# Reordering the late-phase SBUF buffers that share space with the early-phase buffers

A Trainium2 kernel in raw Bass, reviewed for correctness before it was run.

## The reference

~~~python
import numpy as np
import jax
import jax.numpy as jnp
def _softmax(x, axis=-1):
    return jax.nn.softmax(x, axis=axis)
def _gelu(x):
    return jax.nn.gelu(x, approximate=True)
def _silu(x):
    return jax.nn.silu(x)
def _sigmoid(x):
    return jax.nn.sigmoid(x)
def _layernorm(x, axis=-1, eps=1e-05):
    m = jnp.mean(x, axis=axis, keepdims=True)
    v = jnp.var(x, axis=axis, keepdims=True)
    return (x - m) / jnp.sqrt(v + eps)
def _scatter_add(tgt, idx, src, axis=0):
    return tgt.at[idx].add(src)
def _segment_sum(src, seg, n):
    return jax.ops.segment_sum(src, seg, n)
kernel_name = 'mk_adaln_d1_jaxref_r2_60d3a0'
def setup_inputs(seed: int=0):
    np.random.seed(seed)
    _w = jnp.asarray
    def _L0_attn_setup():
        import jax, jax.numpy as jnp
        import numpy as np
        EMBED_DIM = 512
        NUM_HEADS = 16
        HEAD_DIM = EMBED_DIM // NUM_HEADS
        def _feature_map(x):
            return jax.nn.elu(x) + 1.0
        def _split_heads(x, bsz, seq_len):
            return x.reshape(bsz, seq_len, NUM_HEADS, HEAD_DIM).transpose(0, 2, 1, 3)
        key = jax.random.key(seed)
        ks = jax.random.split(key, 9)
        s = 0.02
        E = EMBED_DIM
        return {'hidden_states': jax.random.normal(ks[0], (4, 2048, E), dtype=jnp.float32), 'Wq': jax.random.normal(ks[1], (E, E), dtype=jnp.float32) * s, 'bq': jnp.zeros((E,), dtype=jnp.float32), 'Wk': jax.random.normal(ks[2], (E, E), dtype=jnp.float32) * s, 'bk': jnp.zeros((E,), dtype=jnp.float32), 'Wv': jax.random.normal(ks[3], (E, E), dtype=jnp.float32) * s, 'bv': jnp.zeros((E,), dtype=jnp.float32), 'Wo': jax.random.normal(ks[4], (E, E), dtype=jnp.float32) * s, 'bo': jnp.zeros((E,), dtype=jnp.float32)}
    _L0_attn_in = _L0_attn_setup()
    def _L0_ffn_setup():
        import jax, jax.numpy as jnp
        import numpy as np
        B, S, H, DV = (4, 2048, 512, 512)
        E, INNER, P, K = (8, 32, 8, 2)
        def _ln(v, g, b, eps=1e-05):
            m = jnp.mean(v, axis=-1, keepdims=True)
            var = jnp.var(v, axis=-1, keepdims=True)
            return (v - m) * jax.lax.rsqrt(var + eps) * g + b
        key = jax.random.key(seed)
        ks = jax.random.split(key, 8)
        sc = lambda d: 1.0 / np.sqrt(d)
        return {'x': jax.random.normal(ks[0], (B, S, H), jnp.float32), 'Wv': jax.random.normal(ks[1], (DV, H), jnp.float32) * sc(H), 'bv': jnp.zeros((DV,), jnp.float32), 'Wg': jax.random.normal(ks[2], (E, DV), jnp.float32) * sc(DV), 'bg': jnp.zeros((E,), jnp.float32), 'Wp': jax.random.normal(ks[3], (E, P, DV), jnp.float32) * sc(DV), 'alpha': jnp.zeros((), jnp.float32), 'g_r': jnp.ones((E,), jnp.float32), 'b_r': jnp.zeros((E,), jnp.float32), 'g_c': jnp.ones((E,), jnp.float32), 'b_c': jnp.zeros((E,), jnp.float32), 'W1': jax.random.normal(ks[4], (E, INNER, DV), jnp.float32) * sc(DV), 'b1': jnp.zeros((E, INNER), jnp.float32), 'W2': jax.random.normal(ks[5], (E, DV, INNER), jnp.float32) * sc(INNER), 'b2': jnp.zeros((E, DV), jnp.float32)}
    _L0_ffn_in = _L0_ffn_setup()
    _L0_c = _w((lambda *s: np.random.randn(*s).astype(np.float32) * 0.05)(1, 512))
    _L0_wmod = _w((lambda *s: np.random.randn(*s).astype(np.float32) * 0.05)(512, 6 * 512) * 512 ** (-0.5))
    _d = {'L0_attn_hidden_states': _L0_attn_in['hidden_states'], 'L0_attn_Wq': _L0_attn_in['Wq'], 'L0_attn_bq': _L0_attn_in['bq'], 'L0_attn_Wk': _L0_attn_in['Wk'], 'L0_attn_bk': _L0_attn_in['bk'], 'L0_attn_Wv': _L0_attn_in['Wv'], 'L0_attn_bv': _L0_attn_in['bv'], 'L0_attn_Wo': _L0_attn_in['Wo'], 'L0_attn_bo': _L0_attn_in['bo'], 'L0_ffn_Wv': _L0_ffn_in['Wv'], 'L0_ffn_bv': _L0_ffn_in['bv'], 'L0_ffn_Wg': _L0_ffn_in['Wg'], 'L0_ffn_bg': _L0_ffn_in['bg'], 'L0_ffn_Wp': _L0_ffn_in['Wp'], 'L0_ffn_alpha': _L0_ffn_in['alpha'], 'L0_ffn_g_r': _L0_ffn_in['g_r'], 'L0_ffn_b_r': _L0_ffn_in['b_r'], 'L0_ffn_g_c': _L0_ffn_in['g_c'], 'L0_ffn_b_c': _L0_ffn_in['b_c'], 'L0_ffn_W1': _L0_ffn_in['W1'], 'L0_ffn_b1': _L0_ffn_in['b1'], 'L0_ffn_W2': _L0_ffn_in['W2'], 'L0_ffn_b2': _L0_ffn_in['b2'], 'L0_c': _L0_c, 'L0_wmod': _L0_wmod}
    _x0 = _d['L0_attn_hidden_states']
    _d['L0_attn_hidden_states'] = jax.random.normal(jax.random.fold_in(jax.random.key(seed), 1), (1, 8192, 512), dtype=_x0.dtype)
    del _x0
    return _d
def reference(L0_attn_hidden_states, L0_attn_Wq, L0_attn_bq, L0_attn_Wk, L0_attn_bk, L0_attn_Wv, L0_attn_bv, L0_attn_Wo, L0_attn_bo, L0_ffn_Wv, L0_ffn_bv, L0_ffn_Wg, L0_ffn_bg, L0_ffn_Wp, L0_ffn_alpha, L0_ffn_g_r, L0_ffn_b_r, L0_ffn_g_c, L0_ffn_b_c, L0_ffn_W1, L0_ffn_b1, L0_ffn_W2, L0_ffn_b2, L0_c, L0_wmod):
    def _L0_attn_ref(hidden_states, Wq, bq, Wk, bk, Wv, bv, Wo, bo):
        import jax, jax.numpy as jnp
        import numpy as np
        EMBED_DIM = 512
        NUM_HEADS = 16
        HEAD_DIM = EMBED_DIM // NUM_HEADS
        def _feature_map(x):
            return jax.nn.elu(x) + 1.0
        def _split_heads(x, bsz, seq_len):
            return x.reshape(bsz, seq_len, NUM_HEADS, HEAD_DIM).transpose(0, 2, 1, 3)
        bsz, tgt_len, _ = hidden_states.shape
        q = _feature_map(hidden_states @ Wq.T + bq)
        k = _feature_map(hidden_states @ Wk.T + bk)
        v = hidden_states @ Wv.T + bv
        q = _split_heads(q, bsz, tgt_len)
        k = _split_heads(k, bsz, tgt_len)
        v = _split_heads(v, bsz, tgt_len)
        KV = jnp.einsum('bhsd,bhsm->bhmd', k, v)
        Z = 1.0 / (jnp.einsum('bhsd,bhd->bhs', q, k.sum(axis=2)) + 1e-06)
        attn = jnp.einsum('bhsd,bhmd,bhs->bshm', q, KV, Z)
        attn = attn.reshape(bsz, tgt_len, EMBED_DIM)
        return attn @ Wo.T + bo
    def _L0_ffn_ref(x, Wv, bv, Wg, bg, Wp, alpha, g_r, b_r, g_c, b_c, W1, b1, W2, b2):
        import jax, jax.numpy as jnp
        import numpy as np
        B, S, H, DV = (4, 2048, 512, 512)
        E, INNER, P, K = (8, 32, 8, 2)
        def _ln(v, g, b, eps=1e-05):
            m = jnp.mean(v, axis=-1, keepdims=True)
            var = jnp.var(v, axis=-1, keepdims=True)
            return (v - m) * jax.lax.rsqrt(var + eps) * g + b
        V = jnp.einsum('bsh,dh->bsd', x, Wv) + bv
        Vf = V.reshape(-1, DV)
        r = Vf @ Wg.T + bg
        pv = jnp.einsum('epd,nd->nep', Wp, Vf)
        c = jnp.sqrt(jnp.sum(pv * pv, axis=-1)) / np.sqrt(P)
        s = _ln(r, g_r, b_r) + jax.nn.sigmoid(alpha) * _ln(c, g_c, b_c)
        topv, sel = jax.lax.top_k(s, K)
        w = jax.nn.softmax(topv, axis=-1)
        delta = jnp.zeros_like(Vf)
        for e in range(E):
            h = jax.nn.silu(Vf @ W1[e].T + b1[e])
            out = h @ W2[e].T + b2[e]
            we = jnp.sum(jnp.where(sel == e, w, 0.0), axis=-1)
            delta = delta + out * we[:, None]
        return (Vf + delta).reshape(V.shape)
    x = L0_attn_hidden_states
    mod = (_silu(L0_c) @ L0_wmod).reshape(L0_c.shape[0], 6, 1, -1)
    sa, ca, ga, sb, cb, gb = (mod[:, 0], mod[:, 1], mod[:, 2], mod[:, 3], mod[:, 4], mod[:, 5])
    ga = (2 * (ga >= 0) - 1) * jnp.maximum(jnp.abs(ga), 0.25)
    gb = (2 * (gb >= 0) - 1) * jnp.maximum(jnp.abs(gb), 0.25)
    h = _layernorm(x, axis=-1) * (1 + ca) + sa
    x = x + ga * _L0_attn_ref(h, L0_attn_Wq, L0_attn_bq, L0_attn_Wk, L0_attn_bk, L0_attn_Wv, L0_attn_bv, L0_attn_Wo, L0_attn_bo)
    h = _layernorm(x, axis=-1) * (1 + cb) + sb
    x = x + gb * _L0_ffn_ref(h, L0_ffn_Wv, L0_ffn_bv, L0_ffn_Wg, L0_ffn_bg, L0_ffn_Wp, L0_ffn_alpha, L0_ffn_g_r, L0_ffn_b_r, L0_ffn_g_c, L0_ffn_b_c, L0_ffn_W1, L0_ffn_b1, L0_ffn_W2, L0_ffn_b2)
    return x
_drawn_inputs = setup_inputs
def setup_inputs(seed=0):
    import zlib
    import numpy as np
    out = dict(_drawn_inputs(seed))
    spreads = {'L0_attn_bq': (0.0, 2.0),
     'L0_attn_bk': (0.0, 2.0),
     'L0_attn_bv': (0.0, 0.56),
     'L0_attn_bo': (0.0, 0.294),
     'L0_ffn_bv': (0.0, 0.1),
     'L0_ffn_bg': (0.0, 0.404),
     'L0_ffn_g_r': (1.0, 0.548),
     'L0_ffn_b_r': (0.0, 0.344),
     'L0_ffn_g_c': (1.0, 0.6),
     'L0_ffn_b_c': (0.0, 0.485),
     'L0_ffn_b1': (0.0, 0.689),
     'L0_ffn_b2': (0.0, 0.431)}
    factors = {'L0_attn_Wq': 21.946, 'L0_attn_Wk': 8.0, 'L0_attn_Wv': 8.0, 'L0_attn_Wo': 4.293}
    for name, (base, spread) in spreads.items():
        noise = np.random.default_rng([zlib.crc32(name.encode()), seed]).standard_normal(out[name].shape)
        drawn = base * np.exp(spread * noise) if base else spread * noise
        out[name] = jnp.asarray(drawn.astype(out[name].dtype))
    for name, factor in factors.items():
        out[name] = (out[name] * factor).astype(out[name].dtype)
    return out
~~~

## The kernel before

This version failed with a data race:

~~~text
RaceCondition: Single-core race (core 0)
WRITE(ws) without proper synchronization with prior op READ(k_lo) which is PE instruction #2403, but this WRITE is only synchronized with PE instructions through #2392.
Prior Instruction I-14072 :  PE Matmult out=[dt.float32@ps_set+1536:[[4096, 128], [1, 512]]] in=[dt.float32r@k_lo_set+512:[[1024, 128], [1, 512]], dt.float32r@xn_hi_set+896:[[1024, 128], [1, 128]]] start_tensor_calc=False stop_tensor_calc=False tile_size=(128, 128) tile_position=(0, 0) 
Current Instruction I-2243 :  PL Memset out=[dt.float32@ws_set:[[128, 128], [1, 128]]] mode=Const constant=0  update:S[b_cleared]++1
~~~

Parts that the change does not touch are left out, as marked.

~~~python
from contextlib import ExitStack
import concourse.bass as bass
from concourse import mybir
ALU = mybir.AluOpType
ACT = mybir.ActivationFunctionType
AX = mybir.AxisListType
F32 = mybir.dt.float32
F32R = mybir.dt.float32r
P = 128
D = 512
KB = D // P
HEADS = 16
DH = D // HEADS
E = 8
INNER = 32
PD = 8
HID = E * INNER
PV = E * PD
C = HID + PV + E
CG = C // DH + 1
EPS = 1e-5
SMALL_LOADS = 15
WARM_UP = 10
LATE_GAP = 8192
SENTINEL = -3.0e38
TAKEN = -3.3e38
PREP = {0: ["bq", ""], 13: ["sb", ""], 17: ["gb", ""], 19: ["", "cat0"], 20: ["", "cat1"], 21: ["", "cat2"],
        22: ["", "cat3"], 24: ["", "fv0"], 25: ["u0", ""], 27: ["", "fv1"], 28: ["u1", ""], 30: ["", "fv2"], 31: ["u2", ""],
        33: ["", "fv3"], 34: ["u3", ""], 36: ["bc", ""], 38: ["", "bfv"], 40: ["", "w20"], 42: ["", "w21"],
        44: ["", "v0"], 45: ["", "v1"], 46: ["", "v2"], 47: ["", "v3"], 48: ["", "bv"], 50: ["", "ga"], 52: ["", "o0"],
        53: ["", "o1"], 54: ["", "o2"], 55: ["", "o3"]}
PREP_STEPS = 57
MOD2_LOADS = {-1: 0, 1: 1, 6: 2, 9: 3}
def f32(ap):
    return ap.bitcast(F32)
def wait_count(eng, sem, n):
    if not isinstance(n, int) or n > 0:
        eng.wait_ge(sem, n)
def sweep_tiles(step, first, last):
    for i in range(first, last + 1):
        step(i, i % 2)
def sweep_pairs(step, first, last):
    for j in range(first, last + 1):
        step(j)
def prep_job(i, n):
    return [j for j in PREP.get(i, [])[n:n + 1] if j]
def live(t, tiles):
    return not isinstance(t, int) or 0 <= t < tiles
def strided(ap, j):
    return ap.rearrange("p (i j d) -> p i j d", i=KB, j=KB)[:, :, j, :]
def landed(t, slot):
    return (t - slot) * 8 + 16
def bounced(t, slot):
    return (t - slot) * 8
def regrouped(t, slot):
    return (t - slot) * 32
def build(nc, x, Wq, bq, Wk, bk, Wv, bv, Wo, bo, fWv, fbv, Wg, bg, Wp, alpha, g_r, b_r, g_c, b_c,
          W1, b1, W2, b2, c, wmod, out):
    T = x.shape[1] // P
    assert T % 2 == 0 and T > PREP_STEPS
    J = T // 2
    xt = x.rearrange("a (t p) d -> (a t p) d", p=P)
    ot = out.rearrange("a (t p) d -> (a t p) d", p=P)
    x2_dram = nc.dram_tensor("x2_scratch", [T * P, D], F32, kind="Internal").ap()
    xn_dram = nc.dram_tensor("xn_scratch", [T * P, D], F32, kind="Internal").ap()
    q_dram = nc.dram_tensor("q_scratch", [T * P, D], F32, kind="Internal").ap()
    def rows(i):
        return bass.ds(i * P, P)
    ctx = ExitStack()
    with ctx:
        def sb(name, shape, dt=F32, stack=ctx):
            return stack.enter_context(nc.sbuf_tensor(name, shape, dt))
        def sem(name):
            return ctx.enter_context(nc.semaphore(name))
        ps = ctx.enter_context(nc.psum_tensor("ps", [P, 8, D], F32))
        ident = sb("ident", [P, P])
        headmask = sb("headmask", [P, P])
        ones = sb("ones", [P, P])
        neg_half = sb("neg_half", [P, 8])
        half = sb("half", [P, 2 * E])
        raw_v = sb("raw_v", [P, KB, D])
        bo_ga = sb("bo_ga", [P, D])
        bvp_col = sb("bvp_col", [P, KB])
        rt = sb("rt", [P, 5, E])
        al = sb("al", [P, 4])
        mod_turn = sb("mod_turn", [P, 2, P])
        mod_turn4 = sb("mod_turn4", [P, 2, P])
        ca1_col = sb("ca1_col", [P, KB])
        ca4_col = sb("ca4_col", [P, KB])
        ks_acc = sb("ks_acc", [P, D])
        c_col = sb("c_col", [P, 3, KB])
        wvT = sb("wvT", [P, KB, D])
        woT = raw_v
        sb_col = sb("sb_col", [P, KB])
        cb1_col = sb("cb1_col", [P, KB])
        small = sb("small", [P, 2])
        qf = sb("qf", [P, 2, D])
        out_t = qf
        xin = sb("xin", [P, 2, D])
        stats = sb("stats", [P, 2, 6])
        mv = sb("mv", [P, 2, 2])
        veps = sb("veps", [P, 2])
        rstd = sb("rstd", [P, 2])
        xn = sb("xn", [P, 2, D])
        first = ExitStack()
        raw_k = sb("raw_k", [P, KB, D], F32, first)
        raw_q = sb("raw_q", [P, KB, D], F32, first)
        mod1 = sb("mod1", [P, D], F32, first)
        wm_in = sb("wm_in", [P, 2, KB, D], F32, first)
        first.close()
        acc_fv = sb("acc_fv", [P, D])
        bf_row = sb("bf_row", [P, C])
        c_hi = sb("c_hi", [P, KB, C], F32R)
        c_lo = sb("c_lo", [P, KB, C], F32R)
        w2_hi = sb("w2_hi", [P, 2, D], F32R)
        w2_lo = sb("w2_lo", [P, 2, D], F32R)
        b2st = sb("b2st", [P, 2, D], F32R)
        v_hi = sb("v_hi", [P, KB, D], F32R)
        v_lo = sb("v_lo", [P, KB, D], F32R)
        xT_hi = sb("xT_hi", [P, 2, D], F32R)
        xT_lo = sb("xT_lo", [P, 2, D], F32R)
        early = ExitStack()
        wk_hi = sb("wk_hi", [P, KB, D], F32R, early)
        wk_lo = sb("wk_lo", [P, KB, D], F32R, early)
        wq_hi = sb("wq_hi", [P, KB, D], F32R, early)
        wq_lo = sb("wq_lo", [P, KB, D], F32R, early)
        k_hi = sb("k_hi", [P, 2, D], F32R, early)
        k_lo = sb("k_lo", [P, 2, D], F32R, early)
        xn_hi = sb("xn_hi", [P, 2, D], F32R, early)
        xn_lo = sb("xn_lo", [P, 2, D], F32R, early)
        raw_o = sb("raw_o", [P, KB * D], F32, early)
        raw_fv = sb("raw_fv", [P, KB, D], F32, early)
        raw_cat = sb("raw_cat", [P, CG, P], F32, early)
        raw_w2 = sb("raw_w2", [P, 2, D], F32, early)
        col_in = sb("col_in", [P, 2, P], F32, early)
        col_turn = sb("col_turn", [P, 2, P], F32, early)
        fbv_row = sb("fbv_row", [P, D], F32, early)
        b2raw = sb("b2raw", [P, D], F32, early)
        bcat = sb("bcat", [P, C], F32, early)
        acc_v = sb("acc_v", [P, D], F32, early)
        mod2 = sb("mod2", [P, 4, D], F32, early)
        wtmp = sb("wtmp", [P, 2, D], F32, early)
        catT = sb("catT", [P, KB, CG * DH], F32, early)
        acc_c = sb("acc_c", [P, C], F32, early)
        bk_row = sb("bk_row", [P, D], F32, early)
        xq = sb("xq", [P, 2, D], F32, early)
        exp_k = sb("exp_k", [P, 2, D], F32, early)
        zk = sb("zk", [P, 2, D], F32, early)
        kf = zk
        bq_row = sb("bq_row", [P, D], F32, early)
        zq = qf
        exp_q = sb("exp_q", [P, 2, D], F32, early)
        early.close()
        late = ExitStack()
        aT_hi = sb("aT_hi", [P, 2, 2 * P], F32R, late)
        wT_hi = sb("wT_hi", [P, P], F32R, late)
        aT_lo = sb("aT_lo", [P, 2, 2 * P], F32R, late)
        qT_hi = sb("qT_hi", [P, 2, D], F32R, late)
        qT_lo = sb("qT_lo", [P, 2, D], F32R, late)
        g_hi = sb("g_hi", [P, KB, D], F32R, late)
        g_lo = sb("g_lo", [P, KB, D], F32R, late)
        zf = sb("zf", [P, 2, C + E], F32, late)
        sq = sb("sq", [P, 2, PV], F32, late)
        th = sb("th", [P, 2, HID], F32, late)
        hz = sb("hz", [P, 2, HID], F32, late)
        c2 = sb("c2", [P, 2, E], F32, late)
        cn = sb("cn", [P, 2, E], F32, late)
        csum = sb("csum", [P, 2], F32, late)
        row_sum = sb("row_sum", [P, 2], F32, late)
        neg_mean = sb("neg_mean", [P, 2], F32, late)
        sq_sum = sb("sq_sum", [P, 2], F32, late)
        shift = sb("shift", [P, 2], F32, late)
        rsq = sb("rsq", [P, 2, 2, E], F32, late)
        rvar = sb("rvar", [P, 4], F32, late)
        rve = sb("rve", [P, 4], F32, late)
        rrs = sb("rrs", [P, 2, 2], F32, late)
        rcg = sb("rcg", [P, 2, 2, E], F32, late)
        s2 = sb("s2", [P, 2, 2, E], F32, late)
        s3 = sb("s3", [P, 2, E], F32, late)
        sx = sb("sx", [P, 2, 16], F32, late)
        m8 = sb("m8", [P, 2, 8], F32, late)
        top = sb("top", [P, 2, 8], F32, late)
        marked = sb("marked", [P, 2, 16], F32, late)
        sm = sb("sm", [P, 2, E], F32, late)
        ex = sb("ex", [P, 2, E], F32, late)
        wn = sb("wn", [P, 2, E], F32, late)
        wsum = sb("wsum", [P, 2], F32, late)
        winv = sb("winv", [P, 2], F32, late)
        wt = sb("wt", [P, 2, E], F32, late)
        aw = sb("aw", [P, 2, HID], F32, late)
        ws = sb("ws", [P, P], F32, late)
        den = sb("den", [P, 2, HEADS], F32, late)
        den_eps = sb("den_eps", [P, 2, HEADS], F32, late)
        zr = sb("zr", [P, 2, HEADS], F32, late)
        late_gap = sb("late_gap", [P, LATE_GAP // 4], F32, late)
        q_in = sb("q_in", [P, 4 * D], F32, late)
        xb = sb("xb", [P, 2, 2, D], F32, late)
        ks_q = sb("ks_q", [P, P], F32, late)
        outer = sb("outer", [P, P], F32, late)
        x1 = sb("x1", [P, 6 * D], F32, late)
        qks = sb("qks", [P, 2, D], F32, late)
        x2q = sb("x2q", [P, 2, D], F32, late)
        qz = sb("qz", [P, 2, D], F32, late)
        qTf = sb("qTf", [P, 2, D], F32, late)
        mt = [x1[:, b * D:(b + 1) * D] for b in range(KB)]
        kvm = x1[:, 4 * D:5 * D].rearrange("p (b n) -> p b n", n=P)
        late.close()
        c_in = sem("c_in")
        wk_in = sem("wk_in")
        wq_in = sem("wq_in")
        silu_done = sem("silu_done")
        k_psum_turned = sem("k_psum_turned")
        q_psum_turned = sem("q_psum_turned")
        k_turned = sem("k_turned")
        q_turned = sem("q_turned")
        o_turned = sem("o_turned")
        bias_turned = sem("bias_turned")
        w_turned = sem("w_turned")
        ca_done = sem("ca_done")
        sa_psum = sem("sa_psum")
        mod1_done = sem("mod1_done")
        rows_kept = sem("rows_kept")
        wma_in = [sem(f"wma_in{b}") for b in range(KB)]
        wmv_in = [sem(f"wmv_in{v}") for v in range(4)]
        bias_in = sem("bias_in")
        v_in = sem("v_in")
        o_in = sem("o_in")
        fv_in = sem("fv_in")
        cat_in = sem("cat_in")
        w2_in = sem("w2_in")
        rows_in = sem("rows_in")
        b2_zeroed = sem("b2_zeroed")
        rows_cleared = sem("rows_cleared")
        pool_const = sem("pool_const")
        pool_step = sem("pool_step")
        dve_const = sem("dve_const")
        dve_step = sem("dve_step")
        c_exp = sem("c_exp")
        al_exp = sem("al_exp")
        mod2_done = sem("mod2_done")
        mod4_turned = sem("mod4_turned")
        acc_step = sem("acc_step")
        wlo_done = sem("wlo_done")
        cat_done = sem("cat_done")
        m_block = sem("m_block")
        kv_cleared = sem("kv_cleared")
        mt_dve = sem("mt_dve")
        mt_act = sem("mt_act")
        kvm_done = sem("kvm_done")
        ksq_done = sem("ksq_done")
        b_cleared = sem("b_cleared")
        prep_psum = sem("prep_psum")
        prep_hi = sem("prep_hi")
        prep_taken = sem("prep_taken")
        prep_tmp = sem("prep_tmp")
        weights_ready = sem("weights_ready")
        x_in = [sem("x_in0"), sem("x_in1")]
        stats_done = sem("stats_done")
        mv_done = sem("mv_done")
        veps_done = sem("veps_done")
        rstd_done = sem("rstd_done")
        xn_done = sem("xn_done")
        xnh_done = sem("xnh_done")
        xnl_done = sem("xnl_done")
        xTb_done = sem("xTb_done")
        xTh_done = sem("xTh_done")
        xTl_done = sem("xTl_done")
        k_psum = sem("k_psum")
        zk_done = sem("zk_done")
        rk_done = sem("rk_done")
        ek_done = sem("ek_done")
        kf_done = sem("kf_done")
        kh_done = sem("kh_done")
        kl_done = sem("kl_done")
        ks_done = sem("ks_done")
        m_done = sem("m_done")
        q_psum = sem("q_psum")
        zq_done = sem("zq_done")
        rq_done = sem("rq_done")
        eq_done = sem("eq_done")
        qf_done = sem("qf_done")
        q_out = [sem("q_out0"), sem("q_out1")]
        xn_out = [sem("xn_out0"), sem("xn_out1")]
        xq_in = [sem("xq_in0"), sem("xq_in1")]
        bx_in = sem("bx_in")
        q_back = sem("q_back")
        qks_done = sem("qks_done")
        den_done = sem("den_done")
        deneps_done = sem("deneps_done")
        zr_done = sem("zr_done")
        qz_done = sem("qz_done")
        xb_done = sem("xb_done")
        neg_mean_done = sem("neg_mean_done")
        sq_sum_done = sem("sq_sum_done")
        bveps_done = sem("bveps_done")
        brstd_done = sem("brstd_done")
        shift_done = sem("shift_done")
        hz_done = sem("hz_done")
        csum_done = sem("csum_done")
        cc_done = sem("cc_done")
        rsq_done = sem("rsq_done")
        rvar_done = sem("rvar_done")
        rve_done = sem("rve_done")
        rrs_done = sem("rrs_done")
        rcg_done = sem("rcg_done")
        s2_done = sem("s2_done")
        s3_done = sem("s3_done")
        sx_done = sem("sx_done")
        m8_done = sem("m8_done")
        sm_done = sem("sm_done")
        top_done = sem("top_done")
        ex_done = sem("ex_done")
        marked_done = sem("marked_done")
        wn_done = sem("wn_done")
        wsum_done = sem("wsum_done")
        winv_done = sem("winv_done")
        wt_done = sem("wt_done")
        wth_done = sem("wth_done")
        aw_done = sem("aw_done")
        qT_done = sem("qT_done")
        qTh_done = sem("qTh_done")
        qTl_done = sem("qTl_done")
        o_psum = sem("o_psum")
        x1_done = sem("x1_done")
        x2_done = sem("x2_done")
        x2T_psum = sem("x2T_psum")
        x2T_turned = sem("x2T_turned")
        x2_out = [sem("x2_out0"), sem("x2_out1")]
        x2_back = [sem("x2_back0"), sem("x2_back1")]
        x2Th_done = sem("x2Th_done")
        x2Tl_done = sem("x2Tl_done")
        f_psum = sem("f_psum")
        zf_done = sem("zf_done")
        sq_done = sem("sq_done")
        th_done = sem("th_done")
        c2_done = sem("c2_done")
        cn_done = sem("cn_done")
        aT_psum = sem("aT_psum")
        aTh_done = sem("aTh_done")
        aTl_done = sem("aTl_done")
        y_v_done = sem("y_v_done")
        y_psum = sem("y_psum")
        fin_done = sem("fin_done")
        stored = [sem("stored0"), sem("stored1")]
        def q_of(j):
            return q_in[:, j % 2 * 2 * D:(j % 2 + 1) * 2 * D]
        def x1_of(j, h):
            return x1[:, (j % 3 * 2 + h) * D:(j % 3 * 2 + h + 1) * D]
        bank_xT = ps[:, 4, :]
        bank_k, bank_q = ps[:, 6, :], ps[:, 7, :]
        bank_qaT, bank_x2T = ps[:, 4, :], ps[:, 2, :]
        def bank_y(h):
            return ps[:, h, :]
        def bank_v(j, h):
            return (bank_o(1), bank_x2T)[h] if j == J - 1 else bank_y(h)
        FIRST_TURNED, LAST_TURNED = 3, J - 2
        two_aT = ps[:, 4:6, 0:2 * P]
        def by_pe(j):
            return j < FIRST_TURNED or j > LAST_TURNED
        def bank_o(h):
            return ps[:, 5 + h, :]
        def bank_f(h):
            return ps[:, 3 + 4 * h, 0:C]
        JOBS = ["sa", "bk"]
        BANK = {"sa": 0, "bk": 2}
        K_BANK, Q_BANK = (5, 6, 7, 2), (3, 5, 7, 4)
        for step_jobs in PREP.values():
            JOBS += [j for j in step_jobs if j and j[0] != "v" and j[:3] != "cat"]
            BANK.update({j: 5 for j in step_jobs if j})
        BANK["bq"] = 3
        IN_LOOP = len(JOBS)
        JOBS += ["ks", "kv", "g0", "g1", "g2", "g3"]
        BANK.update(zip(JOBS[IN_LOOP:], (5, 6, 0, 1, 3, 4)))
        JOB = {j: n for n, j in enumerate([j for j in JOBS if j[0] != "o" and j[:2] != "w2"])}
        SUMMED = {j: n for n, j in enumerate([j for step_jobs in PREP.values() for j in step_jobs
                                              if j[:3] == "cat" or j[:2] == "fv" or j[:1] in ("u", "v")])}
        W_TURNS = {j: n for n, j in enumerate([j for step_jobs in PREP.values() for j in step_jobs
                                               if j[:3] == "cat" or j[:2] == "w2" or j[:1] in ("o", "v")])}
        TAKE = {j: n for n, j in enumerate([j for j in JOBS if j not in SUMMED])}
        def bank(j):
            return ps[:, BANK[j], :]
        def bank_free(eng, j):
            before = [k for k in JOBS[:JOBS.index(j)] if BANK[k] == BANK[j]]
            if before and before[-1] in TAKE:
                eng.wait_ge(prep_taken, TAKE[before[-1]] + 1)
            elif before:
                eng.wait_ge(acc_step, SUMMED[before[-1]] + 1)
        HI_JOBS = (["k0", "k1", "k2", "k3", "q0", "q1", "q2", "q3"]
                   + [j for j in JOBS if j[:2] in ("fv", "w2") or j[0] == "u"] + ["g0", "g1", "g2", "g3"])
        HI = {j: n for n, j in enumerate(HI_JOBS)}
        TMP_JOBS = [j for j in HI_JOBS if j[0] in "fw"]
        TMP = {j: n for n, j in enumerate(TMP_JOBS)}
        k_turn = [exp_k[:, 0, :], exp_k[:, 1, :], zk[:, 0, :], zk[:, 1, :]]
        q_turn = [exp_q[:, 0, :], exp_q[:, 1, :], zq[:, 0, :], zq[:, 1, :]]
        sa1_col = mod_turn[:, 0, :].rearrange("p (j t) -> p j t", t=DH)[:, :, 0]
        sa4_col = mod_turn4[:, 0, :].rearrange("p (j t) -> p j t", t=DH)[:, :, 0]
        fbv_col = col_turn[:, 1, :].rearrange("p (j t) -> p j t", t=DH)[:, :, 0]
        bv_col = col_turn[:, 0, :].rearrange("p (j t) -> p j t", t=DH)[:, :, 0]
        def quarter(i):
            return slice(DH * i, DH * (i + 1))
        def slab(raw, b):
            return raw.rearrange("p (g j f) -> p g j f", j=KB, f=DH)[:, :, b, :]
        def groups(row):
            return row.rearrange("p (g t) -> p g t", t=DH)
        def quarters(row):
# ... lines 406 to 559 left out
        def _(pool):
# ... lines 561 to 629 left out
            q_times_ks(0)
            nc.gpsimd.memset(sx[:], SENTINEL).then_inc(b_cleared, 1)
            nc.gpsimd.memset(top[:], SENTINEL).then_inc(b_cleared, 1)
            nc.gpsimd.memset(ws[:], 0.0).then_inc(b_cleared, 1)
            q_times_ks(1)
            biased_x(1)
# ... lines 636 to 668 left out
        def _(act):
# ... lines 670 to 764 left out
            def den_plus_eps(j):
                act.wait_ge(den_done, j + 1)
                wait_count(act, zr_done, j)
                nc.scalar.activation(den_eps[:], den[:], ACT.Copy, bias=1e-6).then_inc(deneps_done, 1)
            def aT_high(j):
                act.wait_ge(aT_psum, j + 1)
# ... lines 771 to 893 left out
        def _(dve):
# ... lines 895 to 994 left out
            GA, SB, CB, GB = range(4)
# ... lines 996 to 1032 left out
            LOGITS = slice(HID + PV, C)
# ... lines 1034 to 1183 left out
            def denominators(j):
                dve.wait_ge(qks_done, j + 1)
                wait_count(dve, deneps_done, j)
                nc.vector.tensor_reduce(den[:].rearrange("p h n -> p (h n)"), qks[:].rearrange("p h (n d) -> p (h n) d", d=DH),
                                        AX.X, ALU.add).then_inc(den_done, 1)
            def inverses(j):
                dve.wait_ge(deneps_done, j + 1)
                wait_count(dve, qz_done, j)
                nc.vector.reciprocal(zr[:], den_eps[:]).then_inc(zr_done, 1)
            def scaled_q(j):
                dve.wait_ge(zr_done, j + 1)
                wait_count(dve, qT_done, j)
                nc.vector.tensor_tensor(
                    qz[:].rearrange("p h (n d) -> p (h n) d", d=DH),
                    q_of(j).rearrange("p (n d) -> p n d", d=DH),
                    zr[:].rearrange("p h n -> p (h n)").unsqueeze(2).to_broadcast([P, 2 * HEADS, DH]),
                    ALU.mult).then_inc(qz_done, 1)
            def residual(j, h):
# ... lines 1202 to 1266 left out
            def scores(j):
# ... lines 1268 to 1273 left out
                dve.wait_ge(s3_done, j + 1)
                nc.vector.tensor_tensor(sx[:, :, 0:E], s3[:], bias_row.unsqueeze(1).to_broadcast([P, 2, E]),
                                        ALU.add).then_inc(sx_done, 1)
                dve.wait_ge(sx_done, j + 1)
                for h in range(2):
                    nc.vector.max(m8[:, h, :], sx[:, h, 0:E]).then_inc(m8_done, 1)
                dve.wait_ge(m8_done, 2 * j + 2)
                nc.vector.tensor_copy(top[:, :, 0:2], m8[:, :, 0:2]).then_inc(top_done, 1)
                nc.vector.tensor_tensor(sm[:], sx[:, :, 0:E], over(m8[:, :, 0], [P, 2, E]), ALU.subtract).then_inc(sm_done, 1)
                dve.wait_ge(top_done, j + 1)
                for h in range(2):
                    nc.vector.match_replace(marked[:, h, 0:14], top[:, h, :], sx[:, h, 0:14], TAKEN).then_inc(marked_done, 1)
            def weights(j):
                dve.wait_ge(ex_done, j + 1)
# ... lines 1288 to 1298 left out
                wait_count(dve, aT_psum, j)
                ws_pair = ws[:].rearrange("p (h r e) -> p h r e", h=2, r=2)
                nc.vector.tensor_copy(ws_pair[:, :, :, 0:E].bitcast(F32R),
                                      wt[:].unsqueeze(2).to_broadcast([P, 2, 2, E])).then_inc(wth_done, 1)
# ... lines 1303 to 1452 left out
        def _(pe):
# ... lines 1454 to 1523 left out
            SUMS = {"ga": 0, "gb": 3}
# ... lines 1525 to 1656 left out
            def turn_hidden(j):
                pe.wait_ge(aw_done, j + 1)
                wait_count(pe, aTl_done, j)
                pe.wait_ge(x1_done, min(2 * j + 5, T - 1))
                nc.tensor.transpose(bank_qaT[:, 2 * P:3 * P], ws[:], ident[:])
                turn(bank_qaT, aw[:, 0, :], 2)
                turn(bank_o(0), aw[:, 1, :], 2).then_inc(aT_psum, 1)
# ... lines 1664 to 1706 left out
_INS = ["L0_attn_hidden_states", "L0_attn_Wq", "L0_attn_bq", "L0_attn_Wk", "L0_attn_bk", "L0_attn_Wv",
# ... lines 1708 to 1710 left out
def kernel(**inputs):
# ... lines 1712 to 1717 left out
    for name in _INS:
# ... lines 1719 to 1722 left out
        args.append(nc.dram_tensor(f"in_{name}_dram", a.shape, _mybir.dt.from_np(a.dtype), kind="ExternalInput").ap())
    shape = inputs["L0_attn_hidden_states"].shape
    args.append(nc.dram_tensor("out_0_dram", shape, _mybir.dt.float32, kind="ExternalOutput").ap())
# ... lines 1726 to 1729 left out
~~~

## The change

The kernel overlays the buffers of its second pass on SBUF that the first pass no longer needs, so their addresses follow the order of the `sb(..., late)` calls. The previous version cleared `ws` while TensorE could still be reading the last `k_lo` tile underneath it. This version moves `ws`, `sx` and `top`, which the Pool engine presets early, to the end of the late stack. It also moves `den`, `den_eps` and `zr` behind `x2q`. The new homes lie over `mod2` and `wtmp`, which only the weight preparation uses.

~~~diff
--- before.py
+++ after.py
@@ -176,33 +176,33 @@
         rrs = sb("rrs", [P, 2, 2], F32, late)
         rcg = sb("rcg", [P, 2, 2, E], F32, late)
         s2 = sb("s2", [P, 2, 2, E], F32, late)
         s3 = sb("s3", [P, 2, E], F32, late)
-        sx = sb("sx", [P, 2, 16], F32, late)
         m8 = sb("m8", [P, 2, 8], F32, late)
-        top = sb("top", [P, 2, 8], F32, late)
         marked = sb("marked", [P, 2, 16], F32, late)
         sm = sb("sm", [P, 2, E], F32, late)
         ex = sb("ex", [P, 2, E], F32, late)
         wn = sb("wn", [P, 2, E], F32, late)
         wsum = sb("wsum", [P, 2], F32, late)
         winv = sb("winv", [P, 2], F32, late)
         wt = sb("wt", [P, 2, E], F32, late)
         aw = sb("aw", [P, 2, HID], F32, late)
-        ws = sb("ws", [P, P], F32, late)
-        den = sb("den", [P, 2, HEADS], F32, late)
-        den_eps = sb("den_eps", [P, 2, HEADS], F32, late)
-        zr = sb("zr", [P, 2, HEADS], F32, late)
         late_gap = sb("late_gap", [P, LATE_GAP // 4], F32, late)
         q_in = sb("q_in", [P, 4 * D], F32, late)
         xb = sb("xb", [P, 2, 2, D], F32, late)
         ks_q = sb("ks_q", [P, P], F32, late)
         outer = sb("outer", [P, P], F32, late)
         x1 = sb("x1", [P, 6 * D], F32, late)
         qks = sb("qks", [P, 2, D], F32, late)
         x2q = sb("x2q", [P, 2, D], F32, late)
+        den = sb("den", [P, 2, HEADS], F32, late)
+        den_eps = sb("den_eps", [P, 2, HEADS], F32, late)
+        zr = sb("zr", [P, 2, HEADS], F32, late)
         qz = sb("qz", [P, 2, D], F32, late)
         qTf = sb("qTf", [P, 2, D], F32, late)
+        sx = sb("sx", [P, 2, 16], F32, late)
+        top = sb("top", [P, 2, 8], F32, late)
+        ws = sb("ws", [P, P], F32, late)
         mt = [x1[:, b * D:(b + 1) * D] for b in range(KB)]
         kvm = x1[:, 4 * D:5 * D].rearrange("p (b n) -> p b n", n=P)
         late.close()
         c_in = sem("c_in")
~~~

## The check

The check is the build for the chip, then a run in the instruction-level simulator with its race detector on. The run must end, and the outputs must be finite and agree with the reference within bounds. The ways it can end:

A. it passes
B. a data race: two accesses to the same memory (SBUF, PSUM or DRAM) that nothing orders, a PSUM bank conflict among them
C. a semaphore race: a wait that different increments can meet, or an increment or clear that is not ordered with a wait and can change what the wait sees
D. deadlock or hang: instructions wait on each other for ever, whether the build finds the cycle, the simulator stops, or the run times out
E. NaN or inf turns up in an output or on the way
F. wrong values: finite, but they differ from the reference by more than the check allows
G. a read of memory that was never written or still holds another tile's data, or an access out of bounds
H. the build refuses the kernel: no space, an operand or instruction that the hardware rules do not allow, or a check of the builder such as low-precision accumulation
I. the chip stops the program with an error

## The review, before the run

The diff changes only declaration order. No wait, increment, shape or dtype moves, so the risk lies in the addresses. The `early` and `late` stacks start at the same base. The offsets below are bytes per partition from that base, with each buffer rounded up to 32 bytes.

**Early map.** `k_hi` is 32768–36864, `k_lo` 36864–40960, `xn_hi` 40960–45056, `xn_lo` 45056–49152 and `raw_o` 49152–57344. Further on, `raw_fv` ends at 65536, `mod2` is 84768–92960 and `wtmp` is 92960–97056.

**Late map before.** `aw` ended at 40064, `ws` was 40064–40576, and `den`, `den_eps` and `zr` ended at 40960. `late_gap` (`LATE_GAP = 8192`) was then 40960–49152, exactly `xn_hi` plus `xn_lo`, and `q_in` began at 49152 on `raw_o`. This fits the reported race, since `ws` sat in `k_lo[:, 1, :]` (38912–40960). The exact fit also shows the purpose of the gap: it keeps early-filled buffers off `xn_hi` and `xn_lo`.

**Late map after.** The buffers removed ahead of the gap total 128 (`sx`) + 64 (`top`) + 512 (`ws`) + 384 (`den`, `den_eps`, `zr`) = 1088 bytes. `LATE_GAP` is unchanged.
- `aw` now ends at 39872.
- `late_gap` is 39872–48064.
- `q_in` is 48064–56256.

`xn_lo[:, 1, :]` is 47104–49152, so `q_in` now covers its last 1088 bytes, elements 240–511. That is the start of `q_of(0)`.

**What orders that overlap.** The writer is the load of pair 0's q into `q_in`. The readers are the last odd tile's matmuls, which use the `xn_lo` slot 1 blocks as the low part of `xn`.
- The issuing code of the load is not shown, but the old race report bounds it.
- In Pool order, `q_times_ks(0)` runs before the `ws` memset. It must wait for the q load because it consumes `q_of(0)`.
- At that memset Pool was ordered with PE only through #2392, while #2403 is a `k_lo` by `xn_hi` matmul of slot 1.
- Four blocks of three products make 12 matmuls, so #2393 to about #2404 would be the last tile's group, including its `xn_lo` products.
- Had the q load waited for that group, Pool would have inherited the ordering through `q_back`. It had not, so nothing orders the load after those reads.
- The load may also precede the final write of `xn_lo` slot 1.

The Trainium skill's architecture overview says engines run in parallel and are ordered only by semaphores, so program position does not help. The detector should report the DMA write to `q_in` against an access to `xn_lo`.

**Second shift.** `xb` moves from 57344 to 56256 and now covers the last 1088 bytes of `raw_o`. The `o0`–`o3` jobs run at steps 52–55, so an early Pool write there is also doubtful. The hidden code leaves this open.

**Checked and found safe**
- `sx`, `top` and `ws` now occupy 94528–95232, over `wtmp`. `TMP_JOBS` contains only `fv` and `w2` jobs, whose last PREP entry is step 42, and the last other job that uses `wtmp` is `ga`, at step 50. The reported `k_lo` race is removed.
- `den`, `den_eps` and `zr` occupy 85952–86336, over `mod2`. They are written behind `qks_done`, `den_done` and `deneps_done`, after preparation.
- `m8`, `marked`, `sm` and `aw` stay over `k_lo`, and phase B writes them behind later waits.
- The stack still ends at 95232, so there is no space problem and `bk_row`, `zk` and `exp_q` stay untouched.
- `b_cleared` still receives the same three increments, so counts and deadlock behaviour are unchanged.
- The memsets still fill all of `sx`, `top` and `ws`, so there is no new unwritten read. The arithmetic is the same.

The least trusted place is `late_gap = sb("late_gap", [P, LATE_GAP // 4], F32, late)` with `q_in` directly after it. The gap needs 1088 more bytes to keep `q_in` at 49152.

Chances: A 4%, B 90%, C 1%, D 1%, E 1%, F 1%, G 1%, H 1%, I 0%.

Forecast: B.

## The result

The version failed with a data race.

~~~text
RaceCondition: Single-core race (core 0)
WRITE(q_in) without proper synchronization with prior op READ(xn_lo) which is PE instruction #2349, but this WRITE is only synchronized with PE instructions through #2331. The current op is SDMA packets on HWDGE queue of SP (qSPDynamicHW) engines 0,1,2,3,4,5,6,7,8,9,10,11,12,13,14,15 (#499 on engine 0).
Prior Instruction I-14008 :  PE Matmult out=[dt.float32@ps_set+512:[[4096, 128], [1, 512]]] in=[dt.float32r@k_hi_set+512:[[1024, 128], [1, 512]], dt.float32r@xn_lo_set+640:[[1024, 128], [1, 128]]] start_tensor_calc=False stop_tensor_calc=False tile_size=(128, 128) tile_position=(0, 0) 
Current Instruction I-873 :  SP DMACopy wait:S[q_out1]>=32 out=[dt.float32@q_in_set:[[2048, 32], [128, 8], [1, 128]]] in=[dt.float32@q_scratch_set:[[512, 32], [16384, 8], [1, 128]]] queue=qSPDynamicHW mode=Copy oob_is_err=True cce_op=AluOpType.bypass single_packet=False ant_dge_precooked=True  update:S[q_back]+=16
~~~

## The repair

A later version passed the same check. Against the failing version:

~~~diff
--- before.py
+++ after.py
@@ -15,19 +15,19 @@
 INNER = 32
 PD = 8
 HID = E * INNER
 PV = E * PD
 C = HID + PV + E
 CG = C // DH + 1
 EPS = 1e-5
 SMALL_LOADS = 15
 WARM_UP = 10
-LATE_GAP = 8192
+LATE_GAP = 9280
 SENTINEL = -3.0e38
 TAKEN = -3.3e38
 PREP = {0: ["bq", ""], 13: ["sb", ""], 17: ["gb", ""], 19: ["", "cat0"], 20: ["", "cat1"], 21: ["", "cat2"],
         22: ["", "cat3"], 24: ["", "fv0"], 25: ["u0", ""], 27: ["", "fv1"], 28: ["u1", ""], 30: ["", "fv2"], 31: ["u2", ""],
         33: ["", "fv3"], 34: ["u3", ""], 36: ["bc", ""], 38: ["", "bfv"], 40: ["", "w20"], 42: ["", "w21"],
         44: ["", "v0"], 45: ["", "v1"], 46: ["", "v2"], 47: ["", "v3"], 48: ["", "bv"], 50: ["", "ga"], 52: ["", "o0"],
         53: ["", "o1"], 54: ["", "o2"], 55: ["", "o3"]}
 PREP_STEPS = 57
 MOD2_LOADS = {-1: 0, 1: 1, 6: 2, 9: 3}
~~~

## Why

**The fault.** The change takes six buffers out of the part of the `late` stack ahead of `late_gap` and puts them after it, but keeps `LATE_GAP = 8192`. With each buffer rounded up to 32 bytes, they are `sx` 128, `top` 64, `ws` 512, and `den`, `den_eps` and `zr` 128 each. Together that is 1088 bytes per partition.

Offsets are counted from the base that the `early` and `late` stacks share:
- `xn_hi` and `xn_lo` occupy 40960–49152.
- Before the change `zr` ended at 40960, so `late_gap` covered exactly 40960–49152 and `q_in` began at 49152, over `raw_o`.
- After the change `aw` ends at 39872, `late_gap` ends at 48064, and `q_in` begins there. Its first 1088 bytes lie on the tail of `xn_lo[:, 1, :]` (47104–49152), which is elements 240–511 of that slot.

**How the message comes about.** The read is `xn_lo_set+640` with 128 elements, so elements 128–255 of slot 1, or bytes 47616–48128. It meets `q_in` in the last 64 bytes, 48064–48128. Elements 0–127 of slot 1 end at 47616 and cannot collide, so this is the lowest block that can.

The write is the SP load from `q_scratch` into `q_in_set`: 32 partitions with 8 × 128 elements each, all 1024 columns of `q_of(0)` on those partitions. The wait printed on it is `S[q_out1]>=32`. That semaphore is named for the q stores, and its wait does not order the load after the reads of `xn_lo`. Everything that orders the load reaches PE only through #2331, and the read is #2349, so the detector reports the pair. In the earlier layout the same load landed on `raw_o`, and no race on `q_in` was reported before the run stopped at `ws`.

**The repair.** The only changed line is `LATE_GAP = 9280`, which is 8192 + 1088. The gap now runs from 39872 to 49152 and `q_in` starts at 49152 again. `xb` returns to 57344, off the end of `raw_o`. This is a cure: the load and the read no longer share any byte, so no wait is needed between them. No synchronisation was added, and the check was not silenced.

The buffers behind the gap also move up by 1088 bytes. `den`, `den_eps` and `zr` become 87040–87424, over `mod2`. `sx`, `top` and `ws` become 95616–96320, still inside `wtmp` (92960–97056). The passing run accepts those places.

Moving `ws` is what took it off `k_lo`, the race of the first version. That part of the change was sound and the repair leaves it alone. The waits, counts and arithmetic are the same in all three versions, since neither diff touches them. What changed is which bytes the unordered load falls on.

**Not settled.** The SP code that issues the load is left out, so the source of the ordering through #2331 is not visible. Which tile #2349 belongs to cannot be counted out; only slot 1 is certain. Whether the shifted `xb` would also have raced with `raw_o` is not run, because the simulator stopped at the first report. A wait on PE before the q load, in place of the larger gap, is also not run.

## On a chip

Yes, it could do harm on a chip: the load can put q values into `xn_lo` bytes that TensorE has still to read, and the products with `k_hi` would then be wrong. This rests on the shared addresses in the code and on the Trainium skill's architecture overview, which says that engines run in parallel and that unsynchronised access to the same memory is a real hazard. No run shown tells whether the timing on silicon would hit it.

## The review in hindsight

The review was right, in letter and in cause. The deciding step was to lay out both stacks in bytes. It saw that `late_gap` had been exactly `xn_hi` plus `xn_lo`, and concluded that "`q_in` now covers its last 1088 bytes, elements 240–511". It then used the old report to argue that Pool, behind `q_times_ks(0)`, knew PE only through #2392, so the q load could know no more. The repair adds exactly the 1088 bytes it asked for.

One part was tighter than the evidence. It named the readers as "the last odd tile's matmuls" and placed that tile's group at "#2393 to about #2404". The tool named #2349, with the load ordered only through #2331. Provided that `q_times_ks(0)`, whose code is not shown, waits for the load, the old report gave an upper bound on what the load could have waited for, and it could not pick out the colliding instruction. The conclusion, a race of `q_in` with `xn_lo`, held all the same.

The doubt about `xb` over `raw_o` was put as open, and it stays open.

## What to carry to other kernels

When buffers overlay an earlier phase by declaration order, moving one declaration shifts every buffer between its old place and its new one, so list byte offsets before and after for all of them and not only for the buffer being moved. A padding buffer with a fixed size depends on the sizes in front of it: recompute it whenever something ahead of it is added or removed. For each moved or shifted buffer, check what ordering its first writes, by a DMA or by an engine, have with the last reads and writes of the earlier buffer in its new bytes. An earlier race report helps here, since "only synchronized with PE instructions through" bounds what the reported write, and whatever that write had itself waited for, was ordered after.
